# A change to a kernel

A Trainium2 kernel in raw Bass for eight cores. Each change is traced through the code before it is run; then its result is given, and at the end why.

## The inputs

The reference program's inputs, by name, type and shape, before any split over the cores:

~~~text
L0_attn_hidden_states: float32 [8, 2048, 2048]
L0_attn_Wq: float32 [2048, 2048]
L0_attn_Wk: float32 [2048, 2048]
L0_attn_Wv: float32 [2048, 2048]
L0_attn_Wb: float32 [2048, 2048]
L0_attn_Wo: float32 [2048, 2048]
L0_ffn_W_g: float32 [8192, 2048]
L0_ffn_W_u: float32 [8192, 2048]
L0_ffn_W_d: float32 [2048, 8192]
~~~

## The kernel

This version passes the check below. Parts that the changes do not touch are left out, as marked.

~~~python
import contextlib
import numpy as np
import concourse.bass as bass
import concourse.mybir as mybir
from concourse.bass_utils import run_bass_kernel_spmd
F32 = mybir.dt.float32
BF16 = mybir.dt.bfloat16
F16 = mybir.dt.float16
FP8 = mybir.dt.float8e4
AF = mybir.ActivationFunctionType
ALU = mybir.AluOpType
AX = mybir.AxisListType
S = 2048
D = 2048
FH = 8192
NG = 4
NT = 4
NM = NG * NT
NB = S // 128
NDC = D // 128
NE = 8
NSTRIP = 192
NUNIT = NSTRIP // 2
NSA = 76
NRING = 3
LN_EPS = 1e-5
RMS_EPS = 1e-8
MAGIC = 12582912.0
A0 = 4608
B0 = A0 + 6 * 16384
C0 = B0 + 2 * 16384
D0 = C0 + 36 * 1024
E0 = D0 + 20 * 1024
F0 = E0 + 3 * 1024
W_SLOT_OF_ACC = (4, 5, 0, 1)
def build():
    nc = bass.Bass("TRN2", target_bir_lowering=False, dynamic_dma_scratch_size=4096)
    def dram(name, shape, dt, kind="Internal"):
        return nc.dram_tensor(name, shape, dt, kind=kind).ap()
    x_h = dram("x", [S, D], F32, "ExternalInput")
    xt_h = dram("xt", [NT, 128, NDC * 512], F32, "ExternalInput")
    wa_h = dram("wa", [20, 128, NDC * 512], F32, "ExternalInput")
    wf_h = dram("wf", [NSTRIP, 128, 2048], F32, "ExternalInput")
    mask_h = dram("maskb", [128, 512], F32, "ExternalInput")
    ident_h = dram("ident", [128, 128], F32, "ExternalInput")
    y_h = dram("y", [S, D], F32, "ExternalOutput")
    sx = dram("sx", [NT, 128, NDC * 512], BF16)
    so = dram("so", [NT, 128, NDC * 512], BF16)
    sh = dram("sh", [S, D], F32)
    sxq = dram("sxq", [4, 128, 8 * 512], F16)
    sis = dram("sis", [S], F32)
    w8g = dram("w8g", [64, 128, 7 * 512], BF16)
    w8d = dram("w8d", [32, 128, 4 * 512], BF16)
    stack = contextlib.ExitStack()
    with stack:
        def at(name, cols, dt, offset):
            return nc.alloc_sbuf_tensor_at(name, [128, cols], dt, offset=offset)
        def sem(name):
            return stack.enter_context(nc.semaphore(name))
        wbuf = [at(f"w_{i}", 8192, BF16, A0 + i * 16384) for i in range(6)]
        xt = [at(f"xt_{i}", 8192, BF16, B0 + i * 16384) for i in range(2)]
        q_sb = [at(f"q_{i}", 2048, BF16, C0 + i * 4096) for i in range(2)]
        k_sb = [at(f"k_{i}", 2048, BF16, C0 + 8192 + i * 4096) for i in range(2)]
        u_sb = [at(f"u_{i}", 2048, BF16, C0 + 16384 + i * 4096) for i in range(2)]
        ost = at("ost", 2048, BF16, C0 + 24576)
        ktok = at("ktok", 512, BF16, C0 + 28672)
        att = at("att", 512, BF16, C0 + 29696)
        st_sb = at("st", 512, BF16, C0 + 30720)
        strip_f = [at(f"stripf_{i}", 2048, F32, F0 + i * 8192) for i in range(2)]
        s8 = [at(f"s8_{i}", 7168, FP8, F0 + 16384 + i * 7168) for i in range(2)]
        mask = at("mask", 512, BF16, E0)
        ident = at("ident_sb", 128, BF16, E0 + 1024)
        stats = at("stats", 96, F32, E0 + 1536)
        iscol = at("iscol", 16, F32, E0 + 2048)
        isbc = at("isbc", 1024, F32, D0 + 16384)
        ot = [at(f"ot_{i}", 8192, BF16, B0 + i * 16384) for i in range(2)]
        xin = [at(f"xin_{i}", 2048, F32, F0 + i * 8192) for i in range(2)]
        zb = at("zb", 2048, F32, F0 + 16384)
        xqt = [at(f"xqt_{i}", 2048, BF16, F0 + 24576 + i * 4096) for i in range(2)]
        xqs = [at(f"xqs_{i}", 2048, F16, C0 + 28672 + i * 4096) for i in range(2)]
        xq = [[at(f"xq_{k}{n}", 4096, F16, A0 + (2 + k) * 16384 + n * 8192) for n in range(2)]
              for k in range(2)]
        sum_t1 = at("sum_t1", 4096, F16, D0)
        sum_t2 = at("sum_t2", 4096, F16, D0 + 8192)
        sum_t4 = at("sum_t4", 4096, F16, C0)
        sum_t3 = xq[0][1]
        acc = [at(f"acc_{i}", 2048, F32, A0 + W_SLOT_OF_ACC[i // 2] * 16384 + (i % 2) * 8192)
               for i in range(8)]
        p_sb = at("p", 8192, BF16, B0)
        wd_w = [at(f"wd_{i}", 4096, FP8, B0 + 16384 + i * 4096) for i in range(4)]
        p1_sb = at("p1", 512, F32, C0 + 8192)
        u2_sb = at("u2", 512, F32, C0 + 10240)
        u3_sb = at("u3", 512, F32, C0 + 12288)
        gu_w = [at(f"gu_{i}", 7168, FP8, C0 + 14336 + i * 7168) for i in range(NRING)]
        products = ((0, xq[0][0], 0), (5, sum_t2, 1), (1, sum_t3, 2), (2, xq[1][0], 0),
                    (4, sum_t1, 3), (3, sum_t4, 2), (6, xq[1][1], 3))
        quad_out = ((0, 0), (1, 1), (1, 0), (0, 1))
        pb = [stack.enter_context(nc.psum_tensor(f"pb{i}", [128, 512], F32)) for i in range(4)]
        ps_att, ps_o, ps_st = pb[0], pb[1], pb[2]
        pr = [stack.enter_context(nc.psum_tensor(f"pr{i}", [128, 512], F32)) for i in range(4)]
        banks = pb + pr
        s_const = sem("const_in")
        s_x = [sem(f"x_in{i}") for i in range(2)]
        s_xr = [sem(f"x_back{i}") for i in range(2)]
        s_xsp = [sem(f"x_spilled{i}") for i in range(2)]
        s_w = [sem(f"w_in{i}") for i in range(6)]
        s_w0 = [sem(f"w_first{i}") for i in range(4)]
        s_ost = sem("o_out")
        s_ot = [sem(f"o_in{i}") for i in range(2)]
        s_xin = [sem(f"xrow_in{i}") for i in range(2)]
        s_h = [sem(f"h_out{i}") for i in range(2)]
        s_xqs = [sem(f"xq_out{i}") for i in range(2)]
        s_xqr = [sem(f"xq_in{i}") for i in range(2)]
        s_is = sem("is_out")
        s_isb = sem("is_in")
        s_si = [sem(f"strip_in{i}") for i in range(2)]
        s_so = [sem(f"strip_out{i}") for i in range(2)]
        s_gu = [sem(f"gu_in{i}") for i in range(NRING)]
        s_wd = [sem(f"wd_in{i}") for i in range(4)]
        s_acc = [sem(f"acc_in{i}") for i in range(8)]
        s_y = [sem(f"y_out{i}") for i in range(8)]
# ... lines 122 to 127 left out
        t_tr = sem("xq_transposed")
        t_gu = sem("gu_product")
        t_d = sem("down_mm")
        v_set = sem("consts_set")
        v_u = sem("u_done")
# ... lines 133 to 144 left out
        v_u2 = sem("u2_done")
# ... lines 146 to 160 left out
        a_xq = sem("xq_tok")
        a_p1 = sem("p1_copied")
        a_silu = sem("silu_done")
        a_sd3 = sem("ln2_sd")
        a_y = sem("y_done")
        g_s = [sem(f"signs_summed{i}") for i in range(4)]
        def n_proj(m, w, j):
            return (m * 4 + w) * 4 + j + 1
        def n_state(s):
            return s - s // 16 + 1
        def n_consumed(i):
            return n_proj((i // 4) * NT + NT - 1, i % 4, 3)
        def n_w(i):
            return 64 * (i // 6 + (1 if i % 6 else 0))
        def ffn_bank(is_u, k):
            return banks[(0 if is_u else 4) + k]
        def down_bank(tb, dg):
            return banks[(0 if tb % 2 else 4) + dg]
        def strips_due(m, i):
            return min(NSA, ((m - 1) * 12 + i + 1) * NSA // 166)
        def wo_slot(dg):
            return (16 + dg) % 6
        def gpsimd_program(e):
            def load_x(m):
                if m >= 2:
                    e.wait_ge(t_proj, 16 * (m - 1))
                    e.wait_ge(s_xsp[m % 2], 16)
                for c in range(4):
                    cs = slice(c * 2048, (c + 1) * 2048)
                    e.dma_start(xt[m % 2][:, cs], xt_h[m][:, cs]).then_inc(s_x[m % 2], 16)
            def load_w(i):
                if i >= 6:
                    e.wait_ge(t_proj, n_consumed(i - 6))
                for c in range(4):
                    cs = slice(c * 2048, (c + 1) * 2048)
                    e.dma_start(wbuf[i % 6][:, cs], wa_h[i][:, cs],
                                ).then_inc(s_w[i % 6] if i else s_w0[c], 16)
            def unit(n):
                s = s8[n % 2]
                ei, r = n // 12, n % 12
                e.wait_ge(a_sg, 2 * n + 2)
                if r >= 8:
                    e.dma_start(w8d[ei * 4 + r - 8], s[:, 0:4096].bitcast(BF16),
                                ).then_inc(s_so[n % 2], 16)
                    return
                a11, a21, a12, a22, s1, s2, s4 = (s[:, i * 1024:(i + 1) * 1024] for i in range(7))
                done = ei * 8 + r + 1
                e.tensor_tensor(s1, a21, a22, op=ALU.add, saturate=False).then_inc(g_s[0], 1)
                e.wait_ge(g_s[0], done)
                e.tensor_tensor(s2, s1, a11, op=ALU.subtract, saturate=False).then_inc(g_s[1], 1)
                e.tensor_tensor(a21, a11, a21, op=ALU.subtract, saturate=False).then_inc(g_s[2], 1)
                e.wait_ge(g_s[1], done)
                e.tensor_tensor(s4, a12, s2, op=ALU.subtract, saturate=False).then_inc(g_s[3], 1)
                e.wait_ge(g_s[2], done)
                e.wait_ge(g_s[3], done)
                e.dma_start(w8g[ei * 8 + r], s[:, :].bitcast(BF16)).then_inc(s_so[n % 2], 16)
            load_x(0)
            for i in range(4):
                load_w(i)
                if i == 0:
                    e.dma_start(mask[:, :], mask_h[:, :]).then_inc(s_const, 16)
                    e.dma_start(ident[:, :], ident_h[:, :]).then_inc(s_const, 16)
            load_x(1)
            load_w(4)
            load_w(5)
            load_x(2)
            units = 0
            for m in range(1, NM):
                for w in range(4):
                    while units < strips_due(m, min(w * 4 + 3, 11)) // 2:
                        unit(units)
                        units += 1
                    if m % 4 == 3 and m + 3 + w < 20:
                        load_w(m + 3 + w)
                if m == 1:
                    load_x(3)
            for n in range(units, NUNIT):
                unit(n)
        def sync_program(e):
            def store_o(m):
                g, t = m // NT, m % NT
                e.wait_ge(v_o, 4 * (m + 1))
                e.dma_start(so[t][:, g * 2048:(g + 1) * 2048], ost[:, :]).then_inc(s_ost, 16)
            def load_o(t):
                if t < 2:
                    e.wait_ge(t_proj, 16 * (NM - 1 + t))
                else:
                    e.wait_ge(t_wo, 16 * (t - 1))
                e.wait_ge(s_ost, 16 * (13 + t))
                e.dma_start(ot[t % 2][:, :], so[t]).then_inc(s_ot[t % 2], 16)
            def load_xin(b):
                if b >= 2:
                    e.wait_ge(s_h[b % 2], 16 * (b // 2))
                    e.wait_ge(a_z, b - 1)
                else:
                    e.wait_ge(a_sg, NSA)
                e.dma_start(xin[b % 2][:, :], x_h[b * 128:(b + 1) * 128, :]).then_inc(s_xin[b % 2], 16)
            def store_h(b):
                e.wait_ge(a_h, b + 1)
                e.dma_start(sh[b * 128:(b + 1) * 128, :], xin[b % 2][:, :]).then_inc(s_h[b % 2], 16)
            def store_xq(b):
                e.wait_ge(v_tr, 2 * (b + 1))
                cs = slice((b % 4) * 128, (b % 4 + 1) * 128)
                for k in range(2):
                    e.dma_start(sxq[k * 2 + b // 4 - 2].rearrange("p (d s) -> p d s", d=8)[:, :, cs],
                                xqs[b % 2][:, k * 1024:(k + 1) * 1024].rearrange(
                                    "p (d s) -> p d s", d=8)).then_inc(s_xqs[b % 2], 16)
            def share_is(ps):
                e.wait_ge(v_is, 8 * (ps + 1))
                with nc.allow_non_contiguous_dma(reason="1024 scales"):
                    e.dma_start(sis[ps * 1024:(ps + 1) * 1024].rearrange("(b p) -> p b", p=128),
                                iscol[:, ps * 8:(ps + 1) * 8]).then_inc(s_is, 16)
                e.wait_ge(s_is, 16 * (ps + 1))
                if ps:
                    e.wait_ge(v_g, 128)
                e.dma_start(isbc[:, :], sis[ps * 1024:(ps + 1) * 1024].partition_broadcast(128),
                            ).then_inc(s_isb, 16)
            def load_gu(n):
                if n >= NRING:
                    e.wait_ge(t_gu, 7 * (n - NRING + 1))
                elif n == NRING - 1:
                    for i in range(2):
                        e.wait_ge(s_xqs[i], 128)
                else:
                    e.wait_ge(t_o, 4 * NM)
                    e.wait_ge(s_ost, 16 * NM)
                u = n // 8 * 12 + n % 8
                if n < 64:
                    e.wait_ge(s_so[u % 2], 16 * (u // 2 + 1))
                e.dma_start(gu_w[n % NRING][:, :].bitcast(BF16), w8g[n % 64]).then_inc(s_gu[n % NRING], 16)
            def load_wd(qq):
                for dg in range(4):
                    if qq:
                        e.wait_ge(t_d, 32 * qq)
                    else:
                        e.wait_ge(t_wo, 4 * NB)
                    if qq < NE:
                        u = qq * 12 + 8 + dg
                        e.wait_ge(s_so[u % 2], 16 * (u // 2 + 1))
                    e.dma_start(wd_w[dg][:, :].bitcast(BF16), w8d[qq % NE * 4 + dg]).then_inc(s_wd[dg], 16)
            def store_y(ps, tb):
                e.wait_ge(a_y, ps * 8 + tb + 1)
                row = (ps * 8 + tb) * 128
                e.dma_start(y_h[row:row + 128, :], acc[tb][:, :]).then_inc(s_y[tb], 16)
            def load_acc(ps, tb):
                b = ps * 8 + tb
                if ps == 0:
                    e.wait_ge(t_wo, 4 * NB)
                    e.wait_ge(s_h[b % 2], 16 * (b // 2 + 1))
                else:
                    e.wait_ge(s_y[tb], 16)
                e.dma_start(acc[tb][:, :], sh[b * 128:(b + 1) * 128, :]).then_inc(s_acc[tb], 16)
# ... lines 313 to 328 left out
            load_o(1)
            for b in range(NB):
                if b == 2:
                    store_o(NM - 1)
                if b in (4, 8):
                    load_o(b // 4 + 1)
                store_h(b)
                if b + 2 < NB:
                    load_xin(b + 2)
                if b == 9:
                    share_is(0)
                if b >= 11:
                    store_xq(b - 3)
                if b == 10:
                    load_gu(0)
                    load_gu(1)
            for b in (13, 14, 15):
                store_xq(b)
            load_gu(2)
            for ps in range(2):
                for q in range(NE):
                    qq = ps * NE + q
                    for i in range(8):
                        n = qq * 8 + i + NRING
                        if n < 128:
                            load_gu(n)
                        if i == 2:
                            load_wd(qq)
                            if qq == 0:
                                for tb in range(8):
                                    load_acc(0, tb)
                        if qq == NE and i >= 2:
                            store_y(0, i - 2)
                        if qq == NE and i >= 3:
                            load_acc(1, i - 3)
                    if qq == NE:
                        store_y(0, 6)
                        load_acc(1, 5)
                        store_y(0, 7)
                        load_acc(1, 6)
                        load_acc(1, 7)
                    if qq == NE - 1:
                        e.wait_ge(t_gu, 7 * 64)
                        for k in range(2):
                            for i in range(2):
                                e.dma_start(xq[i][k][:, :], sxq[i * 2 + k]).then_inc(s_xqr[i], 16)
                        share_is(1)
            for tb in range(8):
                store_y(1, tb)
            for tb in range(8):
                e.wait_ge(s_y[tb], 32)
        def scalar_program(e):
            def load_strip(i):
                if i < NSTRIP:
                    e.dma_start(strip_f[i % 2][:, :], wf_h[i]).then_inc(s_si[i % 2], 16)
            def sign_strip(i):
                n, half = i // 2, i % 2
                s = s8[n % 2]
                e.wait_ge(s_si[half], 16 * (n + 1))
                if n >= 2:
                    e.wait_ge(s_so[n % 2], 16 * (n // 2))
                if i == NSA + 2:
                    e.wait_ge(t_tr, 2 * NB)
                if n % 12 < 8:
                    out = s[:, 0:4096].rearrange("p (a c) -> p a c", a=2)[
                        :, :, half * 1024:(half + 1) * 1024]
                    src = strip_f[half][:, :].rearrange("p (a c) -> p a c", a=2)
                else:
                    out = s[:, half * 2048:(half + 1) * 2048]
                    src = strip_f[half][:, :]
                e.activation(out, src, AF.Sign, saturate=False).then_inc(a_sg, 1)
                if i + 2 < NSTRIP and i + 2 != NSA and i + 2 != NSA + 1:
                    e.wait_ge(a_sg, i + 1)
                    load_strip(i + 2)
            strips = 0
            for m in range(NM):
                par = m % 2
                for w in range(3):
                    for j in range(4):
                        bank = pr[j]
                        cs = slice(j * 512, (j + 1) * 512)
                        e.wait_ge(t_proj, n_proj(m, w, j))
                        if w == 0:
                            e.activation(q_sb[par][:, cs], bank[:, :], AF.Identity).then_inc(a_q, 1)
                        elif w == 1:
                            e.activation(k_sb[par][:, cs], bank[:, :], AF.Identity).then_inc(a_k, 1)
                        else:
                            e.activation(u_sb[par][:, cs], bank[:, :], AF.Sigmoid).then_inc(a_b, 1)
                        if m:
                            while strips < strips_due(m, w * 4 + j):
                                sign_strip(strips)
                                strips += 1
                if m == 0:
                    load_strip(0)
                    load_strip(1)
            for b in range(NB):
# ... lines 425 to 428 left out
                e.activation(stats[:, c + 26:c + 27], stats[:, c + 25:c + 26], AF.Sqrt,
                             bias=stats[:, 88:89]).then_inc(a_sd, 1)
                e.wait_ge(v_nmr, b + 1)
                e.activation(xin[par][:, :], xin[par][:, :], AF.Identity,
                             bias=stats[:, c + 28:c + 29], scale=stats[:, c + 27:c + 28],
                             ).then_inc(a_h, 1)
                e.wait_ge(v_vr2, b + 1)
                e.activation(stats[:, c + 30:c + 31], stats[:, c + 29:c + 30], AF.Sqrt,
                             bias=stats[:, 89:90]).then_inc(a_sd2, 1)
                e.wait_ge(v_sc, b + 1)
                if b:
                    e.wait_ge(a_xq, b)
                else:
                    for i in range(2):
                        e.wait_ge(s_so[i], 16 * (NSA // 4))
                e.activation(zb[:, :], xin[par][:, :], AF.Identity,
                             bias=stats[:, 90:91], scale=stats[:, c + 33:c + 34],
                             ).then_inc(a_z, 1)
                e.wait_ge(a_z, b + 1)
                if b >= 2:
                    e.wait_ge(t_tr, 2 * (b - 1))
                e.activation(xqt[par][:, :], zb[:, :], AF.Identity,
                             bias=stats[:, 91:92]).then_inc(a_xq, 1)
            def ln2_sd(n):
                c = 40 * (n % 2)
                e.wait_ge(v_var2, n + 1)
                e.activation(stats[:, c + 26:c + 27], stats[:, c + 25:c + 26],
                             AF.Sqrt, bias=stats[:, 88:89]).then_inc(a_sd3, 1)
            def ln2_y(n):
                c = 40 * (n % 2)
                e.wait_ge(v_nmr2, n + 1)
                e.activation(acc[n % 8][:, :], acc[n % 8][:, :], AF.Identity,
                             bias=stats[:, c + 28:c + 29],
                             scale=stats[:, c + 27:c + 28]).then_inc(a_y, 1)
            for i in range(2):
                e.wait_ge(s_h[i], 16 * (NB // 2))
                load_strip(NSA + i)
            for qq in range(2 * NE):
                for i in range(8):
                    n, pair, is_u = qq * 8 + i, qq * 4 + i // 2, i % 2
                    e.wait_ge(t_gu, 7 * n + 1)
                    if n:
                        e.wait_ge(v_u2, n)
                    e.activation(p1_sb[:, :], ffn_bank(is_u, 0)[:, :], AF.Identity).then_inc(a_p1, 1)
                    late = [t for t in range(8) if qq == NE and i and max(t - 1, 0) == i - 1]
                    for tb in late:
                        ln2_sd(tb)
                    if not is_u:
                        for k in range(4):
                            fb, th = quad_out[k]
                            fc = (i // 2) * 2 + fb
                            e.wait_ge(v_g, pair * 4 + k + 1)
                            if qq and i == 0 and k == 0:
                                e.wait_ge(t_d, 32 * qq)
                            e.activation(p_sb[:, fc * 1024 + th * 512:fc * 1024 + (th + 1) * 512],
                                         ffn_bank(0, k)[:, :], AF.Silu).then_inc(a_silu, 1)
                            if k in (0, 2) and strips < NSTRIP:
                                sign_strip(strips)
                                strips += 1
                    else:
                        for k in range(2):
                            if strips < NSTRIP:
                                sign_strip(strips)
                                strips += 1
                    for tb in late:
                        ln2_y(tb)
            for tb in range(8):
                ln2_sd(8 + tb)
                ln2_y(8 + tb)
        def tensor_program(e):
            def proj(m, w, j):
                g, par = m // NT, m % 2
                blk = g * 4 + w
                if j == 0:
                    if blk:
                        e.wait_ge(s_w[blk % 6], n_w(blk))
                    if w == 0 and m < NT:
                        e.wait_ge(s_x[par], 64 * (m // 2 + 1))
                    elif w == 0:
                        e.wait_ge(s_xr[par], 16 * (m // 2 - 1))
                if m == 0 and w == 0:
                    e.wait_ge(s_w0[j], 16)
                if w:
                    e.wait_ge((a_q, a_k, a_b)[w - 1], m * 4 + j + 1)
                elif m:
                    e.wait_ge(v_u, (m - 1) * 4 + j + 1)
                for dc in range(NDC):
                    if w < 2:
                        mm = e.matmul(pr[j][:, :],
                                      wbuf[blk % 6][:, j * 2048 + dc * 128:j * 2048 + (dc + 1) * 128],
                                      xt[par][:, dc * 512:(dc + 1) * 512],
                                      start=(dc == 0), stop=(dc == NDC - 1), skip_group_check=True)
                    else:
                        mm = e.matmul(pr[j][:, :],
                                      xt[par][:, dc * 512 + j * 128:dc * 512 + (j + 1) * 128],
                                      wbuf[blk % 6][:, dc * 512:(dc + 1) * 512],
                                      start=(dc == 0), stop=(dc == NDC - 1), skip_group_check=True)
                mm.then_inc(t_proj, 1)
            def scan_a(m, c):
                par, s = m % 2, m * 4 + c
# ... lines 529 to 536 left out
                for h in range(4):
                    cs = slice(h * 512 + c * 128, h * 512 + (c + 1) * 128)
                    mm = e.transpose(kt[:, h * 128:(h + 1) * 128], k_sb[par][:, cs], ident[:, :])
                mm.then_inc(t_kt, 1)
                for h in range(4):
                    cs = slice(h * 512 + c * 128, h * 512 + (c + 1) * 128)
                    mm = e.matmul(ps_att[:, h * 128:(h + 1) * 128], k_sb[par][:, cs],
                                  q_sb[par][:, cs], start=True, stop=True, skip_group_check=True)
                mm.then_inc(t_att, 1)
            def scan_b(m, c):
                par, s = m % 2, m * 4 + c
# ... lines 548 to 555 left out
                for h in range(4):
# ... lines 557 to 561 left out
                    if not first:
                        mm = e.matmul(ps_o[:, hs], st_sb[:, hs], q_sb[par][:, cs],
                                      start=False, stop=True, skip_group_check=True)
                mm.then_inc(t_o, 1)
                if s % 16 == 15:
                    return
                for h in range(4):
                    hs = slice(h * 128, (h + 1) * 128)
                    us = slice(c * 512 + h * 128, c * 512 + (h + 1) * 128)
                    mm = e.matmul(ps_st[:, hs], ktok[:, hs], u_sb[par][:, us],
                                  start=(first and h == 0), stop=(s % 16 == 14 and h == 3),
                                  skip_group_check=True)
                mm.then_inc(t_st, 1)
            def out_proj(b, dg):
                t = b // 4
# ... lines 577 to 583 left out
                for fc in range(NDC):
                    mm = e.matmul(pr[dg][:, :],
                                  ot[t % 2][:, fc * 512 + (b % 4) * 128:fc * 512 + (b % 4 + 1) * 128],
                                  wbuf[wo_slot(dg)][:, fc * 512:(fc + 1) * 512],
                                  start=(fc == 0), stop=(fc == NDC - 1), skip_group_check=True)
                mm.then_inc(t_wo, 1)
            def transpose_xq(b):
                e.wait_ge(a_xq, b + 1)
                for half in range(2):
                    bank = pb[(b % 2) * 2 + half]
                    if b >= 2:
                        e.wait_ge(v_tr, 2 * (b - 2) + half + 1)
                    for d in range(8):
                        dc = half * 8 + d
                        mm = e.transpose(bank[:, :].bitcast(BF16)[:, d * 128:(d + 1) * 128],
                                         xqt[b % 2][:, dc * 128:(dc + 1) * 128], ident[:, :])
                    mm.then_inc(t_tr, 1)
            for m in range(NM):
                for w in range(4):
# ... lines 603 to 623 left out
            def quad(qq, i):
                n, pair, is_u = qq * 8 + i, qq * 4 + i // 2, i % 2
                w = gu_w[n % NRING]
                e.wait_ge(s_gu[n % NRING], 16 * (n // NRING + 1))
                if i == 0 and qq % NE == 0:
                    e.wait_ge(v_t, 4 * (qq // NE + 1))
                for j, (a, x, k) in enumerate(products):
                    if j in (0, 1, 2, 4):
                        if n == 0:
                            e.wait_ge(v_wo, 4 * (NB - 1) + k + 1)
                        elif n == 1:
                            e.wait_ge(v_tr, 2 * NB - 2 if k < 2 else 2 * NB + k - 3)
                        elif i < 2:
                            e.wait_ge(v_acc, (qq - 1) * 32 + (6 + is_u) * 4 + k + 1)
                        else:
                            e.wait_ge(v_p if is_u else a_silu, 4 * (pair - 1) + k + 1)
                    elif j == 3:
                        e.wait_ge(a_p1, n + 1)
                    elif j == 5:
                        e.wait_ge(v_u3, n + 1)
                    else:
                        e.wait_ge(v_c22, n + 1)
                    for d in range(8):
                        mm = e.matmul(ffn_bank(is_u, k)[:, :],
                                      w[:, a * 1024 + d * 128:a * 1024 + (d + 1) * 128],
                                      x[:, d * 512:(d + 1) * 512],
                                      start=(d == 0 and j in (0, 1, 2, 4)), stop=(d == 7),
                                      skip_group_check=True)
                    mm.then_inc(t_gu, 1)
                    if n == 0 and j == 3:
                        transpose_xq(NB - 2)
                    if n == 1 and j == 1:
                        transpose_xq(NB - 1)
            def down(qq, tb, dg):
                last = qq * 4 + 3
                if tb == 0:
                    e.wait_ge(s_wd[dg], 16 * (qq + 1))
                    e.wait_ge(a_silu, 4 * last + dg + 1)
                elif tb == 1:
                    e.wait_ge(v_p, 4 * last + dg + 1)
                else:
                    e.wait_ge(v_acc, qq * 32 + (tb - 2) * 4 + dg + 1)
                if tb == 0 and dg == 0:
                    e.wait_ge(v_p, 4 * last)
                for kc in range(8):
                    if tb == 0 and dg == 0 and kc == 6:
                        e.wait_ge(v_p, 4 * last + 3)
                    mm = e.matmul(down_bank(tb, dg)[:, :],
                                  p_sb[:, kc * 1024 + tb * 128:kc * 1024 + (tb + 1) * 128],
                                  wd_w[dg][:, kc * 512:(kc + 1) * 512],
                                  start=(kc == 0), stop=(kc == 7), skip_group_check=True)
                mm.then_inc(t_d, 1)
            for qq in range(2 * NE):
                for i in range(8):
# ... lines 678 to 681 left out
        def vector_program(e):
            def scan_a(m, c):
                s = m * 4 + c
                e.wait_ge(t_kt, s + 1)
                if s:
                    e.wait_ge(t_st, n_state(s - 1) if s % 16 else n_state(s - 2))
                e.tensor_copy(ktok[:, :], pb[3][:, :].bitcast(BF16)[:, 0:512]).then_inc(v_kt, 1)
                e.wait_ge(t_att, s + 1)
                if s == 0:
                    e.wait_ge(s_const, 32)
                else:
                    e.wait_ge(t_o, s)
                e.tensor_tensor(att[:, :], ps_att[:, :], mask[:, :], op=ALU.mult).then_inc(v_mask, 1)
            def scan_b(m, c):
                s = m * 4 + c
                e.wait_ge(t_o, s + 1)
                if c == 0 and m:
                    e.wait_ge(s_ost, 16 * m)
                e.tensor_copy(ost[:, :].rearrange("p (h s) -> p h s", h=4)[:, :, c * 128:(c + 1) * 128],
                              ps_o[:, :].rearrange("p (h s) -> p h s", h=4)).then_inc(v_o, 1)
                if s % 16 < 15:
                    e.wait_ge(t_st, n_state(s))
                    e.tensor_copy(st_sb[:, :], ps_st[:, :]).then_inc(v_st, 1)
            def mean_var(src, c, var_sem):
                e.drain()
                for i in range(4):
                    e.bn_stats(stats[:, c + i * 6:c + (i + 1) * 6], src[:, i * 512:(i + 1) * 512])
                e.drain()
                e.bn_aggr(stats[:, c + 24:c + 26], stats[:, c:c + 24]).then_inc(var_sem, 1)
            def scale_shift(c, nmr_sem):
                e.reciprocal(stats[:, c + 27:c + 28], stats[:, c + 26:c + 27])
                e.drain()
                e.tensor_scalar(stats[:, c + 28:c + 29], stats[:, c + 24:c + 25],
                                stats[:, c + 27:c + 28], -1.0,
                                op0=ALU.mult, op1=ALU.mult).then_inc(nmr_sem, 1)
            def ln1_add(b, dg):
                cs = slice(dg * 512, (dg + 1) * 512)
                x = xin[b % 2]
                e.wait_ge(t_wo, b * 4 + dg + 1)
                if dg == 0:
                    e.wait_ge(s_xin[b % 2], 16 * (b // 2 + 1))
                e.tensor_tensor(x[:, cs], x[:, cs], pr[dg][:, :], op=ALU.add).then_inc(v_wo, 1)
            def ln1_stats(b):
                c = 40 * (b % 2)
                mean_var(xin[b % 2], c, v_var)
                e.wait_ge(a_sd, b + 1)
                scale_shift(c, v_nmr)
                e.tensor_scalar(stats[:, c + 29:c + 30], stats[:, c + 25:c + 26],
                                stats[:, c + 27:c + 28], stats[:, c + 27:c + 28],
                                op0=ALU.mult, op1=ALU.mult).then_inc(v_vr2, 1)
# ... lines 732 to 741 left out
                e.wait_ge(a_sd2, b + 1)
                e.reciprocal(stats[:, c + 34:c + 35], stats[:, c + 30:c + 31])
                e.drain()
                e.tensor_scalar(iscol[:, b:b + 1], stats[:, c + 31:c + 32],
                                stats[:, c + 34:c + 35], 1.0 / 127.0,
                                op0=ALU.mult, op1=ALU.mult).then_inc(v_is, 1)
            def evac_xq(b):
                for half in range(2):
                    bank = pb[(b % 2) * 2 + half]
                    src = bank[:, :].bitcast(BF16).rearrange("p (d s) -> p d s", d=8)
                    if b < 8:
                        dst = xq[half][b // 4][:, :].rearrange("p (d s) -> p d s", d=8)[
                            :, :, (b % 4) * 128:(b % 4 + 1) * 128]
                    else:
                        dst = xqs[b % 2][:, half * 1024:(half + 1) * 1024].rearrange(
                            "p (d s) -> p d s", d=8)
                    e.wait_ge(t_tr, 2 * b + half + 1)
                    if b >= 10:
                        e.wait_ge(s_xqs[b % 2], 32 * (b // 2 - 4))
                    e.tensor_copy(dst, src).then_inc(v_tr, 1)
            def xq_sum(i):
                out, a, b = ((sum_t1, xq[0][1], xq[0][0]), (sum_t3, xq[1][1], xq[0][1]),
                             (sum_t2, xq[1][1], sum_t1), (sum_t4, xq[1][0], sum_t2))[i]
                e.drain()
                e.tensor_tensor(out[:, :], a[:, :], b[:, :], op=ALU.subtract).then_inc(v_t, 1)
            def quad_final(qq, i, k):
                pair, is_u = qq * 4 + i // 2, i % 2
                fb, th = quad_out[k]
                fc = (i // 2) * 2 + fb
                bank = ffn_bank(is_u, k)
                if is_u:
                    ts = slice(fc * 1024 + th * 512, fc * 1024 + (th + 1) * 512)
                    e.wait_ge(a_silu, pair * 4 + k + 1)
                    e.tensor_tensor(p_sb[:, ts], p_sb[:, ts], bank[:, :], op=ALU.mult).then_inc(v_p, 1)
                else:
                    if i == 0 and qq % NE == 0 and k == 0:
                        e.wait_ge(s_isb, 16 * (qq // NE + 1))
                    e.tensor_tensor(bank[:, :], bank[:, :], isbc[:, th * 512:(th + 1) * 512],
                                    op=ALU.mult).then_inc(v_g, 1)
            def ln2_stats(n):
                mean_var(acc[n % 8], 40 * (n % 2), v_var2)
            def ln2_scale(n):
                e.wait_ge(a_sd3, n + 1)
                scale_shift(40 * (n % 2), v_nmr2)
            def quad(qq, i):
                n, is_u = qq * 8 + i, i % 2
                b0, b1, b2, b3 = (ffn_bank(is_u, k) for k in range(4))
                e.wait_ge(t_gu, 7 * n + 2)
                e.wait_ge(a_p1, n + 1)
                e.tensor_tensor(u2_sb[:, :], b1[:, :], p1_sb[:, :], op=ALU.add).then_inc(v_u2, 1)
                if n == 1:
                    evac_xq(NB - 1)
                e.wait_ge(t_gu, 7 * n + 3)
                e.drain()
                e.tensor_tensor(u3_sb[:, :], b2[:, :], u2_sb[:, :], op=ALU.add).then_inc(v_u3, 1)
                if qq == NE and i:
                    for tb in range(8):
                        if max(tb - 1, 0) == i - 1:
                            ln2_scale(tb)
                e.wait_ge(t_gu, 7 * n + 4)
                quad_final(qq, i, 0)
                if n == 0:
                    evac_xq(NB - 2)
                e.wait_ge(t_gu, 7 * n + 5)
                e.drain()
                e.tensor_tensor(b1[:, :], b3[:, :], u3_sb[:, :], op=ALU.add).then_inc(v_c22, 1)
                e.drain()
                quad_final(qq, i, 1)
                e.wait_ge(t_gu, 7 * n + 6)
                e.tensor_tensor(b2[:, :], b2[:, :], u2_sb[:, :], op=ALU.add)
                e.drain()
                quad_final(qq, i, 2)
                e.wait_ge(t_gu, 7 * n + 7)
                e.tensor_tensor(b3[:, :], b3[:, :], u2_sb[:, :], op=ALU.add)
                e.drain()
# ... lines 817 to 860 left out
            for qq in range(2 * NE):
# ... lines 862 to 868 left out
                for tb in range(8):
                    for dg in range(4):
                        cs = slice(dg * 512, (dg + 1) * 512)
                        e.wait_ge(t_d, qq * 32 + tb * 4 + dg + 1)
                        if q == 0 and dg == 0:
                            e.wait_ge(s_acc[tb], 16 * (ps + 1))
                        e.scalar_tensor_tensor(
                            acc[tb][:, cs], down_bank(tb, dg)[:, :],
                            iscol[:, ps * 8 + tb:ps * 8 + tb + 1],
                            acc[tb][:, cs], op0=ALU.mult, op1=ALU.add).then_inc(v_acc, 1)
                    if qq == NE - 1 and 2 <= tb < 6:
                        if tb in (2, 4):
# ... lines 881 to 889 left out
            def _(e):
                sync_program(e)
            @block.scalar
            def _(e):
                scalar_program(e)
            @block.tensor
            def _(e):
                tensor_program(e)
            @block.vector
            def _(e):
                vector_program(e)
            @block.gpsimd
            def _(e):
                gpsimd_program(e)
# ... lines 904 to 917 left out
def _ffn_weights(wg, wu, wd):
    out = np.empty((NE, 24, 128, 2048), np.float32)
    for i, w in enumerate((wg, wu)):
        blk = w.reshape(NE, 4, 2, 128, NDC, 128).transpose(0, 1, 2, 5, 4, 3)
        for j in range(2):
            out[:, 2 * i + j:16:4] = blk[:, :, j].reshape(NE, 4, 128, 2048)
    out[:, 16:] = wd.reshape(4, 512, NE, 2, 4, 128).transpose(2, 0, 3, 5, 4, 1).reshape(
        NE, 8, 128, 2048)
    return out.reshape(NSTRIP, 128, 2048)
def kernel(L0_attn_hidden_states, L0_attn_Wq, L0_attn_Wk, L0_attn_Wv,
           L0_attn_Wb, L0_attn_Wo, L0_ffn_W_g, L0_ffn_W_u, L0_ffn_W_d):
    def host(a):
        return np.asarray(a, dtype=np.float32)
    x = host(L0_attn_hidden_states)
    shared = {
# ... lines 933 to 935 left out
        "maskb": np.ascontiguousarray(np.tile(np.triu(np.ones((128, 128), np.float32)), (1, 4))),
# ... lines 937 to 946 left out
~~~

## The check

Each version is built for the chip and then run in the instruction-level simulator with its race detector on. The run must end, and the outputs must be finite and agree with the reference within bounds. A version can fail by a data race, a semaphore race, a deadlock, NaN or inf, wrong values, a read of memory that it has not written, or a refusal by the build. The simulator fills memory that was never written with NaN and refuses most reads of bytes that still belong to an earlier tile.

## Change 1, to the kernel above

~~~diff
--- before.py
+++ after.py
@@ -47,7 +47,7 @@
     sx = dram("sx", [NT, 128, NDC * 512], BF16)
     so = dram("so", [NT, 128, NDC * 512], BF16)
     sh = dram("sh", [S, D], F32)
-    sxq = dram("sxq", [4, 128, 8 * 512], F16)
+    sxq = dram("sxq", [4, 128, 4 * 1024], F16)
     sis = dram("sis", [S], F32)
     w8g = dram("w8g", [64, 128, 7 * 512], BF16)
     w8d = dram("w8d", [32, 128, 4 * 512], BF16)
@@ -77,7 +77,8 @@
         xin = [at(f"xin_{i}", 2048, F32, F0 + i * 8192) for i in range(2)]
         zb = at("zb", 2048, F32, F0 + 16384)
         xqt = [at(f"xqt_{i}", 2048, BF16, F0 + 24576 + i * 4096) for i in range(2)]
-        xqs = [at(f"xqs_{i}", 2048, F16, C0 + 28672 + i * 4096) for i in range(2)]
+        xqs = [at(f"xqs_{i}", 2048, F16, C0 + 28672 + i * 4096) for i in range(2)] + [
+            at(f"xqs_{i}", 2048, F16, B0 + i * 4096) for i in range(2, 4)]
         xq = [[at(f"xq_{k}{n}", 4096, F16, A0 + (2 + k) * 16384 + n * 8192) for n in range(2)]
               for k in range(2)]
         sum_t1 = at("sum_t1", 4096, F16, D0)
@@ -176,6 +177,8 @@
             return banks[(0 if is_u else 4) + k]
         def down_bank(tb, dg):
             return banks[(0 if tb % 2 else 4) + dg]
+        def xqs_of(b):
+            return xqs[b % 2 + (2 if b >= 12 else 0)]
         def strips_due(m, i):
             return min(NSA, ((m - 1) * 12 + i + 1) * NSA // 166)
         def wo_slot(dg):
@@ -221,8 +224,6 @@
                     e.dma_start(mask[:, :], mask_h[:, :]).then_inc(s_const, 16)
                     e.dma_start(ident[:, :], ident_h[:, :]).then_inc(s_const, 16)
             load_x(1)
-            load_w(4)
-            load_w(5)
             load_x(2)
             units = 0
             for m in range(1, NM):
@@ -230,10 +231,14 @@
                     while units < strips_due(m, min(w * 4 + 3, 11)) // 2:
                         unit(units)
                         units += 1
-                    if m % 4 == 3 and m + 3 + w < 20:
-                        load_w(m + 3 + w)
+                    if m % 4 == 3 and w and m + w + 2 < 20:
+                        load_w(m + w + 2)
+                    elif m % 4 == 0 and w == 0:
+                        load_w(m + 5)
                 if m == 1:
                     load_x(3)
+                    load_w(4)
+                    load_w(5)
             for n in range(units, NUNIT):
                 unit(n)
         def sync_program(e):
@@ -260,11 +265,10 @@
                 e.dma_start(sh[b * 128:(b + 1) * 128, :], xin[b % 2][:, :]).then_inc(s_h[b % 2], 16)
             def store_xq(b):
                 e.wait_ge(v_tr, 2 * (b + 1))
-                cs = slice((b % 4) * 128, (b % 4 + 1) * 128)
+                cs = slice((b % 4) * 1024, (b % 4 + 1) * 1024)
                 for k in range(2):
-                    e.dma_start(sxq[k * 2 + b // 4 - 2].rearrange("p (d s) -> p d s", d=8)[:, :, cs],
-                                xqs[b % 2][:, k * 1024:(k + 1) * 1024].rearrange(
-                                    "p (d s) -> p d s", d=8)).then_inc(s_xqs[b % 2], 16)
+                    e.dma_start(sxq[k * 2 + b // 4 - 2][:, cs], xqs_of(b)[:, k * 1024:(k + 1) * 1024],
+                                ).then_inc(s_xqs[b % 2], 16)
             def share_is(ps):
                 e.wait_ge(v_is, 8 * (ps + 1))
                 with nc.allow_non_contiguous_dma(reason="1024 scales"):
@@ -280,7 +284,7 @@
                     e.wait_ge(t_gu, 7 * (n - NRING + 1))
                 elif n == NRING - 1:
                     for i in range(2):
-                        e.wait_ge(s_xqs[i], 128)
+                        e.wait_ge(s_xqs[i], 64)
                 else:
                     e.wait_ge(t_o, 4 * NM)
                     e.wait_ge(s_ost, 16 * NM)
@@ -342,9 +346,10 @@
                 if b == 10:
                     load_gu(0)
                     load_gu(1)
+                if b == 15:
+                    load_gu(2)
             for b in (13, 14, 15):
                 store_xq(b)
-            load_gu(2)
             for ps in range(2):
                 for q in range(NE):
                     qq = ps * NE + q
@@ -354,9 +359,8 @@
                             load_gu(n)
                         if i == 2:
                             load_wd(qq)
-                            if qq == 0:
-                                for tb in range(8):
-                                    load_acc(0, tb)
+                        if qq == 0:
+                            load_acc(0, i)
                         if qq == NE and i >= 2:
                             store_y(0, i - 2)
                         if qq == NE and i >= 3:
@@ -400,6 +404,11 @@
                 if i + 2 < NSTRIP and i + 2 != NSA and i + 2 != NSA + 1:
                     e.wait_ge(a_sg, i + 1)
                     load_strip(i + 2)
+            def copy_p1(n):
+                e.wait_ge(t_gu, 7 * n + 1)
+                if n:
+                    e.wait_ge(v_u2, n)
+                e.activation(p1_sb[:, :], ffn_bank(n % 2, 0)[:, :], AF.Identity).then_inc(a_p1, 1)
             strips = 0
             for m in range(NM):
                 par = m % 2
@@ -435,6 +444,8 @@
                 e.wait_ge(v_vr2, b + 1)
                 e.activation(stats[:, c + 30:c + 31], stats[:, c + 29:c + 30], AF.Sqrt,
                              bias=stats[:, 89:90]).then_inc(a_sd2, 1)
+                if b == NB - 1:
+                    copy_p1(0)
                 e.wait_ge(v_sc, b + 1)
                 if b:
                     e.wait_ge(a_xq, b)
@@ -466,10 +477,8 @@
             for qq in range(2 * NE):
                 for i in range(8):
                     n, pair, is_u = qq * 8 + i, qq * 4 + i // 2, i % 2
-                    e.wait_ge(t_gu, 7 * n + 1)
                     if n:
-                        e.wait_ge(v_u2, n)
-                    e.activation(p1_sb[:, :], ffn_bank(is_u, 0)[:, :], AF.Identity).then_inc(a_p1, 1)
+                        copy_p1(n)
                     late = [t for t in range(8) if qq == NE and i and max(t - 1, 0) == i - 1]
                     for tb in late:
                         ln2_sd(tb)
@@ -480,18 +489,26 @@
                             e.wait_ge(v_g, pair * 4 + k + 1)
                             if qq and i == 0 and k == 0:
                                 e.wait_ge(t_d, 32 * qq)
+                            if n == 0 and k == 0:
+                                for j in range(2):
+                                    e.wait_ge(s_xqs[j], 128)
                             e.activation(p_sb[:, fc * 1024 + th * 512:fc * 1024 + (th + 1) * 512],
                                          ffn_bank(0, k)[:, :], AF.Silu).then_inc(a_silu, 1)
-                            if k in (0, 2) and strips < NSTRIP:
+                            if qq and k == 0 and strips < NSTRIP:
                                 sign_strip(strips)
                                 strips += 1
                     else:
-                        for k in range(2):
-                            if strips < NSTRIP:
+                        for k in range(2 if i == 7 else 1):
+                            if qq and strips < NSTRIP:
                                 sign_strip(strips)
                                 strips += 1
                     for tb in late:
                         ln2_y(tb)
+                for tb in range(8):
+                    if strips < NSTRIP:
+                        e.wait_ge(t_d, qq * 32 + tb * 4 + 1)
+                        sign_strip(strips)
+                        strips += 1
             for tb in range(8):
                 ln2_sd(8 + tb)
                 ln2_y(8 + tb)
@@ -644,9 +661,10 @@
                     else:
                         e.wait_ge(v_c22, n + 1)
                     for d in range(8):
-                        mm = e.matmul(ffn_bank(is_u, k)[:, :],
+                        mm = e.matmul(ffn_bank(is_u, k)[:, :].rearrange("p (b s) -> p b s", b=4),
                                       w[:, a * 1024 + d * 128:a * 1024 + (d + 1) * 128],
-                                      x[:, d * 512:(d + 1) * 512],
+                                      x[:, :].rearrange("p (b c) -> p b c", b=4)[
+                                          :, :, d * 128:(d + 1) * 128],
                                       start=(d == 0 and j in (0, 1, 2, 4)), stop=(d == 7),
                                       skip_group_check=True)
                     mm.then_inc(t_gu, 1)
@@ -748,15 +766,13 @@
             def evac_xq(b):
                 for half in range(2):
                     bank = pb[(b % 2) * 2 + half]
-                    src = bank[:, :].bitcast(BF16).rearrange("p (d s) -> p d s", d=8)
+                    src = bank[:, :].bitcast(BF16)
                     if b < 8:
-                        dst = xq[half][b // 4][:, :].rearrange("p (d s) -> p d s", d=8)[
-                            :, :, (b % 4) * 128:(b % 4 + 1) * 128]
+                        dst = xq[half][b // 4][:, (b % 4) * 1024:(b % 4 + 1) * 1024]
                     else:
-                        dst = xqs[b % 2][:, half * 1024:(half + 1) * 1024].rearrange(
-                            "p (d s) -> p d s", d=8)
+                        dst = xqs_of(b)[:, half * 1024:(half + 1) * 1024]
                     e.wait_ge(t_tr, 2 * b + half + 1)
-                    if b >= 10:
+                    if b in (10, 11, 14, 15):
                         e.wait_ge(s_xqs[b % 2], 32 * (b // 2 - 4))
                     e.tensor_copy(dst, src).then_inc(v_tr, 1)
             def xq_sum(i):
~~~

### Trace

1. The hunks, in order.
 - `sxq` becomes `[4, 128, 4*1024]`, the same size.
 - `xqs` gains entries 2 and 3 at `B0+8192` and `B0+12288`. `xqs_of(b)` picks them for b >= 12.
 - gpsimd: `load_w(4)` and `load_w(5)` move after `load_x(3)`, and later `load_w` calls are shifted by one w.
 - `store_xq` writes contiguous 1024-column blocks. `load_gu(2)` waits for `s_xqs` 64 instead of 128 and moves to b == 15.
 - `load_acc(0, i)` is spread over i.
 - scalar: `copy_p1` is factored out and `copy_p1(0)` moves into b == 15. A wait `s_xqs[j] >= 128` is added before the first Silu. Sign strips are re-paced.
 - tensor: the `quad` operands become block-major views.
 - vector: `evac_xq` copies straight, and waits only for b in (10, 11, 14, 15).

2. Layout. `evac_xq` puts bank column d*128+s of token block b at column (b%4)*1024+d*128+s. The matmul reads `x` as `(b c)` with c=1024 and takes `[:, :, d*128:(d+1)*128]`, that is 4 runs of 128 with step 1024, 512 in all. The output view `(b s)` gives b*128+s, contiguous over one 2 KiB bank. The stores write the same block order, and the reload at qq == 7 copies whole tiles. The sums are elementwise, so both layouts agree. The partition stays in dim 0. Values hold.

3. Weight loads. m=3 issues 6, 7, 8 for w=1..3, and m=4, w=0 issues 9. m=7 gives 10, 11, 12 and m=8 gives 13. m=11 gives 14, 15, 16 and m=12 gives 17. m=15 gives 18, 19, and w=3 would be 20, which is excluded. Each index occurs once, in order. `load_w(9)` waits `n_consumed(3)`=64, which is reached after m=3. Blocks 4 and 5 come after m == 1 and are first used at m=4. Could gpsimd starve the tensor engine? Its waits there include projections 32 and the strips due at m=1, all earlier work. No.

4. New xqs bytes. `xqs_2` and `xqs_3` fill B0+8192..B0+16384, the upper half of `ot[0]` and `p_sb`. `ot[0]` is last read by out_proj for b=8..11. `evac_xq(12)` waits `t_tr >= 25`, behind `a_xq` 13, behind `ln1_add(12)` with `t_wo >= 49`. Those reads have ended.

5. Is p_sb written while the stores still read xqs_2/3? The first Silu pair writes fc 0 and 1, bytes 0..4095, which do not overlap. Upper bytes start at fc=4. The added wait covers them by demanding `s_xqs[j] >= 128` at n=0, k=0. That wait has to be satisfiable, and step 7 follows it.

6. `load_gu(2)` writes gu_w[2] at C0+28672..35840, over `xqs_0/1`. By sync's b == 15, s_xqs[0] has stores for b=8, 10 and 12 issued: 96 possible. Does 64 prove that store 10 has ended? `evac_xq(12)` no longer waits on s_xqs, so nothing printed orders store 10's completion before store 12's issue. Increments of 12 could fill in for 10's. The Trainium skill's DMA page says that two DMAs in flight sharing one semaphore can meet such a wait early, and that completion is not FIFO per issuing engine. s_xqs[1] has only b=9 and 11 issued, exactly 64. This is a possible semaphore race on parity 0, in practice hidden by a whole block's distance. Whether the detector treats same-queue increments as ordered is not shown.

7. The wait from step 5. s_xqs[1] gets 32 each from b=9, 11, 13, 15, so 128 needs `store_xq(15)`. That waits `v_tr >= 32`. v_tr 31 and 32 come from `evac_xq(15)`, which vector's `quad` calls at `if n == 1`. Ahead of it in vector order stands `e.wait_ge(a_p1, n + 1)`, here a_p1 >= 2.
 a_p1 is incremented only in `copy_p1`. `copy_p1(0)` runs at b == 15. `copy_p1(1)` runs in the scalar loop at i=1, after the whole body of i=0. That body's first Silu, n=0 and k=0, now sits behind `s_xqs[1] >= 128`.
 The chain is: scalar waits for store 15, store 15 waits for evac 15, evac 15 waits for a_p1=2, and a_p1=2 waits for scalar. It is a cycle.

8. Could evac 15 happen elsewhere? Its input comes from `transpose_xq(NB - 1)` at `n == 1 and j == 1` in tensor's quad. The printed counts `2 * NB + k - 3` for n=1 also fit evac 15 sitting in n=1. An additional earlier evac in the unseen vector lines would wait for t_tr 31, issued inside quad n=1, whose j=2 product waits v_tr 31. The printed call after the a_p1 wait is therefore the one that counts. The old code had the 128 wait on sync before `load_gu(2)`, used only at n=2, so scalar was free to reach n=1. No such freedom remains.

9. Does `copy_p1(0)` at b == 15 block earlier? It waits `t_gu >= 1`. Product 0 waits `v_wo >= 61`, `s_gu[0]` and `v_t >= 4`. Where `xq_sum` stands is in lines left out, so it is not judged. a_sd2 for b=15 has been issued before it, and `a_xq` 15 for `transpose_xq(14)` was given at b=14. No printed line closes a cycle here.

10. Strips. qq=0 signs 8, giving 84. Each later qq signs 4 + 5 + 8 = 17: 101, 118, 135, 152, 169, 186. In qq=7 the remaining six are signed by i=5. `load_wd(7)` at i == 2 needs all 192. By then sync has issued gu loads up to local quad 5, and scalar's sign at i=5 follows local quad 5's first product, so it would advance. The new `t_d` waits of tb follow that qq's own products, with no cycle. These matter only if n=0 were passed.

11. `load_acc(0, i)` needs t_wo 64 and s_h, long met, and vector waits s_acc before use. It closes.

12. Weighing. The cycle of step 7 exists on every schedule: scalar at n=0, k=0, vector at n=1 and sync in `store_xq(15)` wait on each other. The race of step 6 is only possible, hinging on out-of-order completion of two stores far apart, and ranks second even though its wait stands earlier. The forecast is a hang at the start of the feed-forward part.

Verdict before the run: it deadlocks (chance of passing: 3 in 100).

### Result

The version failed with a semaphore race.

~~~text
SemaphoreRace: SP (I-315) waits for semaphore $124 xq_out0 >= 64, which can be met by SP (I-303) (incremented it to 48), SP (I-304) (incremented it to 64) and also by SP (I-313) (incremented it to 80), SP (I-314) (incremented it to 96): on hardware the wait may pass after either.
~~~

## Trying a fix

Step 6 found it: I-315 is the s_xqs[0] wait in load_gu(2), I-303 and I-304 are store 10, I-313 and I-314 store 12. Calling load_gu(2) at b == 14 puts store 12 behind the wait. Step 7's cycle is mended by moving the Silu wait to n == 4.

~~~diff
--- before.py
+++ after.py
@@ -347,5 +347,5 @@
                     load_gu(0)
                     load_gu(1)
-                if b == 15:
+                if b == 14:
                     load_gu(2)
             for b in (13, 14, 15):
@@ -490,5 +490,5 @@
                             if qq and i == 0 and k == 0:
                                 e.wait_ge(t_d, 32 * qq)
-                            if n == 0 and k == 0:
+                            if n == 4 and k == 0:
                                 for j in range(2):
                                     e.wait_ge(s_xqs[j], 128)
~~~

At b == 14 only stores 8 to 11 have been issued, so each count of 64 is complete and unambiguous. Silu first reaches xqs_2 at fc=4, at n=4, after copy_p1(1) has freed evac 15. Later sxq reloads stay ordered through a_silu and t_gu. The main risk is an unprinted wait around copy_p1(0) or a fault past the first stop; the printed strip counts close. Chance of passing: 85 in 100.

The patched version passed the check.

The pass confirms that with `load_gu(2)` at `b == 14` its wait is no longer ambiguous, and that the version runs through the feed-forward part with the Silu wait at `n == 4`. Neither hunk was tested alone; the patched version was not run on a chip. The patch cures the fault. In exchange, sync now waits for stores 10 and 11 before it issues `store_h(15)` and store 12.

## Why change 1 failed

A wait on a shared DMA semaphore proves that given transfers have ended only if the count is the whole total issued so far, or if later increments are ordered after the wait or after the increments it counted. The message shows this rule applied, and the Trainium skill's DMA page gives the reason: completion is not FIFO per issuing engine. Before the change, `load_gu(2)` waited for 128, the whole total of each semaphore, and `evac_xq(12)` waited for 64, which put store 12 after store 10's completion.

`gu_w[2]` lies over `xqs_0`. Within one ring the weight load's writes come after store 10's reads.

The second fault, read from the code, has its own rule: a wait may not stand ahead of work that its own increments need. The first Silu at n=0 waited for store 15, whose input needs `copy_p1(1)`, later in the same engine's order. The Silu first writes over `xqs_2` at n=4, where the wait can be met.

The trace in hindsight. Step 6 found the right wait, stores and counts, but step 12 ranked it second as "only possible", and step 6 left open "Whether the detector treats same-queue increments as ordered". The message answers that: both stores are SP's, and it reports them as unordered. The check names semaphore races as failures, so a wait that mixed increments can meet fails without the bad timing having to occur. Step 12 even noted that this wait "stands earlier" and still chose the later hang.

Steps 7 and 8 trace a cycle through the Silu wait `s_xqs[1] >= 128`, store 15, `evac_xq(NB - 1)` and `a_p1 >= 2`. Against the printed lines it holds, but no run shows it, because the race was reported first. The patched version does not have it: its wait stands at `n == 4`, after quad n=1 and just before Silu writes fc 4.

To carry over. When a wait on a shared DMA semaphore is lowered or moved, list every increment that is not ordered after the wait; unless the awaited count is their whole total, or those it does not count are ordered after the ones it counts, it is in most cases a semaphore race, on every schedule. Rank it by where the wait stands, not by how unlikely the bad timing looks.
